# A change to a kernel

A Trainium2 kernel in raw Bass. Each change is traced through the code before it is run; then its result is given, and at the end why.

## The inputs

The reference program's inputs, by name, type and shape:

~~~text
L0_attn_x: float32 [4, 1024, 128]
L0_attn_Wqkv: float32 [128, 384]
L0_attn_Wo: float32 [128, 128]
L0_attn_conv_w: float32 [128, 7]
L0_ffn_gate_W: float32 [128, 8]
L0_ffn_W1: float32 [8, 128, 64]
L0_ffn_b1: float32 [8, 64]
L0_ffn_W2: float32 [8, 64, 128]
L0_ffn_b2: float32 [8, 128]
L0_ffn_Ws1: float32 [128, 64]
L0_ffn_bs1: float32 [64]
L0_ffn_Ws2: float32 [64, 128]
L0_ffn_bs2: float32 [128]
L0_ffn_route_scale: float32 []
~~~

## The kernel

This version passes the check below. Parts that the changes do not touch are left out, as marked.

~~~python
from contextlib import ExitStack
import numpy as np
import concourse.bass as bass
from concourse import mybir
F32 = mybir.dt.float32
BF16 = mybir.dt.bfloat16
ALU = mybir.AluOpType
ACT = mybir.ActivationFunctionType
AX_X = mybir.AxisListType.X
P = 128
HEADS = 8
HD = P // HEADS
TAPS = 7
EXPERTS = 8
HID = 64
T = 1024
NT = T // P
HALF = 512
TPH = HALF // P
# ... lines 20 to 34 left out
TERM_BUFS = 4
WARM_UP = 28
FILL_SUM = 12
FILL_FRONT = 5
CH = 5
N_DMA = 16
N_SHIFT_DMA = 16 * 2 * len(SHIFTS)
N_PSA_FULL, N_PSA_FREE = 16, 14
PSA_V_TOK, PSA_FK_TOK, PSA_SCORES, PSA_SCORES_T, PSA_X, PSA_K, PSA_Q, PSA_V = range(8)
PSA_AHEAD = 2 * 4
# ... lines 45 to 56 stand in the diff
    return upto(b, N_PSA_FULL, PSA_AHEAD + 2 * use + half + 1)
def psF_bank(u, use):
    return upto(u, N_FRONT + N_HIDDEN, use) % 2
def freed(b, use, half):
    return upto(b, N_PSA_FREE, PSA_AHEAD + 2 * (use - (use > PSA_SCORES_T)) + half + 1)
class Chain:
    def __init__(self, sem, per_batch):
        self.sem, self.per_batch = sem, per_batch
    def start(self, eng, b):
        self.eng, self.b, self.n = eng, b, 0
    def __call__(self, ins):
        self.n += 1
        ins.then_inc(self.sem, 1)
        self.eng.wait_ge(self.sem, upto(self.b, self.per_batch, self.n))
    def done(self):
        assert self.n == self.per_batch, (self.n, self.per_batch)
def block_kernel(nc, x, Wqkv, Wo, conv_w, gate_W, W1, b1, W2, b2, Ws1, bs1, Ws2, bs2, route_scale, out):
    B = x.shape[0]
    x_tok = x.rearrange("b (j p) c -> b p j c", p=P)
    out_tok = out.rearrange("b (j p) c -> b p j c", p=P)
    with ExitStack() as ctx:
        def sb(name, shape, dt=F32):
            return ctx.enter_context(nc.sbuf_tensor(name, shape, dt))
        def psum(name, shape, dt=F32):
            return ctx.enter_context(nc.psum_tensor(name, shape, dt))
        def sem(name):
# ... lines 83 to 102 stand in the diff
        rscale = sb("rscale", [P, 1])
        row_mean = sb("row_mean", [P, 1 + CH])
        x_in = sb("x_in", [P, NT, P])
# ... lines 106 to 129 left out
        xnT = sb("xnT", [P, T])
        kT = sb("kT", [P, PRE + T])
        vT = sb("vT", [P, VPRE + T])
        qT = sb("qT", [P, T])
        kexp, fkT = sb("kexp", [P, T]), sb("fkT", [P, T])
        qexp, fqT = sb("qexp", [P, T]), sb("fqT", [P, T])
        ksum = sb("ksum", [P, 1])
        kv = sb("kv", [P, P])
        prods = sb("prods", [P, 2 * QUADS, T])
        convT = sb("convT", [P, T])
        tapT = sb("tapT", [P, T])
        space = prods[:].rearrange("p a t -> p (a t)")
        n_terms = TERM_BUFS * NV * P
        terms = space[:, 0:n_terms].rearrange("p (a m c) -> p a m c", a=TERM_BUFS, m=NV)
        low_terms = space[:, n_terms:n_terms + T].rearrange("p (j c) -> p j c", c=P)
        hT = space[:, n_terms + T:n_terms + 2 * T]
# ... lines 146 to 157 stand in the diff
        psG = psum("psG", [P, 2, HALF])
        psH = psum("psH", [P, HALF])
        psY = psum("psY", [P, HALF])
        psF = psum("psF", [P, 2, HALF])
        wqkv_ld, conv_ld, wo_ld, ffn_ld = sem("wqkv_ld"), sem("conv_ld"), sem("wo_ld"), sem("ffn_ld")
        x_in_ld, x_res_ld, out_stored = sem("x_in_ld"), sem("x_res_ld"), [sem(f"out_stored{h}") for h in range(2)]
        pool_set, zeros_set, consts_ready = sem("pool_set"), sem("zeros_set"), sem("consts_ready")
        ident_ready = sem("ident_ready")
        w_zeroed, w_means, w_centred = sem("w_zeroed"), sem("w_means"), sem("w_centred")
        stats1 = sem("stats1")
        bn_done = sem("bn_done")
        ln1_ready, ln2_ready, ln3_ready, ln4_ready = sem("ln1_ready"), sem("ln2_ready"), sem("ln3_ready"), sem("ln4_ready")
        ln1_step, ln2_step, ln3_step, ln4_step = sem("ln1_step"), sem("ln2_step"), sem("ln3_step"), sem("ln4_step")
        xn_ready, xn_kept = sem("xn_ready"), sem("xn_kept")
        psA_full, psA_free, scores_read = sem("psA_full"), sem("psA_free"), sem("scores_read")
        k_feat, q_feat = sem("k_feat"), sem("q_feat")
        fk_ready, fq_ready = sem("fk_ready"), sem("fq_ready")
        kv_summed, kv_ready = sem("kv_summed"), sem("kv_ready")
        prod_ready, group_summed = sem("prod_ready"), sem("group_summed")
        logit_ready, prob_ready, softmax_step = sem("logit_ready"), sem("prob_ready"), sem("softmax_step")
        v_shifted, low_ready, low_used = sem("v_shifted"), sem("low_ready"), sem("low_used")
        pool_prod_ready = sem("pool_prod_ready")
        terms_ready, terms_summed = sem("terms_ready"), sem("terms_summed")
        conv_step, hT_ready, y_ready, yc_ready = sem("conv_step"), sem("hT_ready"), sem("y_ready"), sem("yc_ready")
# ... lines 182 to 190 stand in the diff
        conv_chain = Chain(conv_step, N_CONV_STEPS)
        def bank(tile):
            return tile // TPH, bass.ts(tile % TPH, P)
        def product(eng, s, q):
            off = TERMS[SLOTS * q + s]
            t0 = HALF if off == 512 else 0
            return eng.tensor_tensor(prods[:, QUADS * (s % 2) + q, t0:T], qT[:, t0:T],
                                     kT[:, PRE - off + t0:PRE - off + T], ALU.mult)
        def x2_of(u):
            return x2[:] if u < 2 * B - 2 else qexp[:].rearrange("p (j c) -> p j c", c=P)
# ... lines 201 to 207 stand in the diff
            if u < 2 * B - 2:
                return psF[:, psF_bank(u, N_FRONT + c), :]
            return (psF[:, 0, :], psF[:, 1, :], psY[:], psA[:, 0, :])[LAST_BANKS[last_chunk(u, c)]]
        def outputs(u):
            if u < 2 * B - 3:
                return psG[:, 0, :] if u % 2 else psY[:]
            return psY[:] if u == 2 * B - 1 else psA[:, u % 2, :]
        def output_tile(u, n):
            return (psH if u == 2 * B - 1 and n >= TPH // 2 else outputs(u))[:, bass.ts(n, P)]
# ... lines 217 to 223 stand in the diff
            sp.dma_start(x_in[:], x_tok[0]).then_inc(x_in_ld, 16)
            sp.dma_start(wqkv[:], Wqkv).then_inc(wqkv_ld, 16)
            sp.dma_start(cw[:], conv_w).then_inc(conv_ld, 16)
            sp.dma_start(wo[:], Wo).then_inc(wo_ld, 16)
            sp.dma_start(x_res[:], x_tok[0]).then_inc(x_res_ld, 16)
# ... lines 229 to 240 stand in the diff
            sp.dma_start(rscale[:], route_scale.rearrange("(a n) -> a n", a=1).to_broadcast([P, 1])).then_inc(ffn_ld, 16)
            def load_next(b):
                sp.wait_ge(xn_ready, upto(b, NT, NT))
                sp.dma_start(x_in[:], x_tok[b + 1]).then_inc(x_in_ld, 16)
            def load_residual(b):
                sp.wait_ge(x2_ready, upto(b, NT, 0))
                sp.dma_start(x_res[:], x_tok[b]).then_inc(x_res_ld, 16)
            def shift_v(b):
                sp.wait_ge(psA_free, freed(b, PSA_V_TOK, 1))
                for n, off in enumerate(SHIFTS):
                    sp.dma_start(v_shift[off:P, n], v_tok[0:P - off]).then_inc(v_shifted, 16)
                    sp.dma_start(v_shift[0:off, n, 1:NT], v_tok[P - off:P, 0:NT - 1]).then_inc(v_shifted, 16)
            def store(u):
                for part in end_parts(u):
                    sp.wait_ge(out_ready[u % 2], upto(u // 2, TPH, part[-1] + 1))
                    tiles = slice(u % 2 * TPH + part[0], u % 2 * TPH + part[-1] + 1)
                    sp.dma_start(out_tok[u // 2][:, tiles], y_out[:, tiles]).then_inc(out_stored[u % 2], 16)
# ... lines 258 to 266 left out
                if b:
                    store(2 * b - 2)
# ... lines 269 to 275 stand in the diff
            nc.gpsimd.memset(ident[:], 0.0)
            nc.gpsimd.memset(head_sel[:], 1.0)
            nc.gpsimd.memset(head_mask[:], 1.0)
            nc.gpsimd.memset(slot_sel[:], 0.0)
            nc.gpsimd.memset(gate_sel[:], 0.0)
            nc.gpsimd.memset(mask[:], 0.0).then_inc(pool_set, 1)
            pool.wait_ge(pool_set, 1)
            nc.gpsimd.affine_select(out=ident[:], in_=ident[:], compare_op=ALU.not_equal, fill=1.0, base=0,
                                    pattern=[[-1, P]], channel_multiplier=1).then_inc(ident_ready, 1)
            def constants():
                nc.gpsimd.affine_select(out=head_sel[:], in_=head_sel[:], compare_op=ALU.is_ge, fill=0.0, base=0,
                                        pattern=[[-HD, HEADS]], channel_multiplier=1)
                v = head_mask[:].rearrange("p (h d) -> p h d", h=HEADS)
                nc.gpsimd.affine_select(out=v, in_=v, compare_op=ALU.is_ge, fill=0.0, base=0,
                                        pattern=[[-HD, HEADS], [0, HD]], channel_multiplier=1).then_inc(pool_set, 1)
                pool.wait_ge(pool_set, 2)
                nc.gpsimd.affine_select(out=head_sel[:], in_=head_sel[:], compare_op=ALU.is_ge, fill=0.0, base=HD - 1,
                                        pattern=[[HD, HEADS]], channel_multiplier=-1)
                nc.gpsimd.affine_select(out=v, in_=v, compare_op=ALU.is_ge, fill=0.0, base=HD - 1,
                                        pattern=[[HD, HEADS], [0, HD]], channel_multiplier=-1).then_inc(pool_set, 1)
                pool.wait_ge(pool_set, 3)
# ... lines 297 to 300 left out
            def more_constants():
                for m, off in enumerate(TERMS):
# ... lines 303 to 305 left out
                    else:
                        nc.gpsimd.affine_select(out=v, in_=v, compare_op=ALU.is_ge, fill=-BIG, base=-off,
                                                pattern=[[P, NT], [0, HEADS]], channel_multiplier=1)
                for n, off in enumerate(SHIFTS):
# ... lines 310 to 321 stand in the diff
                pool.wait_ge(step, value)
                return nc.gpsimd.tensor_tensor(rstd[:, cols], var[:, cols], neg_half[:, cols], ALU.pow)
            def ln1(b):
# ... lines 325 to 327 left out
                nc.gpsimd.tensor_scalar(neg_mean[:, b % 3, :], mv[:, :, 0], -1.0, 0.0, ALU.mult, ALU.add)
                rstd_of(var1, mv[:, :, 1], 1.0, rstd1, ln1_step, upto(b, 2, 1), slice(0, NT)).then_inc(ln1_step, 1)
                pool.wait_ge(ln1_step, upto(b, 2, 2))
                nc.gpsimd.tensor_tensor(nmr1[:], neg_mean[:, b % 3, :], rstd1[:], ALU.mult).then_inc(ln1_ready, 1)
# ... lines 332 to 341 left out
            def conv_start(b):
# ... lines 343 to 348 left out
                conv_chain(nc.gpsimd.tensor_scalar(convT[:], vT[:, VPRE:VPRE + T], cw[:, TAPS - 1:TAPS], 0.0,
                                                   ALU.mult, ALU.add))
# ... lines 351 to 360 left out
            def ln3(u):
# ... lines 362 to 365 left out
                nc.gpsimd.tensor_tensor(nmr3[:, cols], neg_mean[:, u // 2 % 3, cols], rstd3[:, cols],
                                        ALU.mult).then_inc(ln3_ready, 1)
# ... lines 368 to 383 left out
            for b in range(B + 1):
                attn, ffn, more = b < B, b >= 1, b < B - 1
# ... lines 386 to 415 left out
        def _(act):
            def copy(dst, src):
                return nc.scalar.activation(dst, src, ACT.Copy)
            def evacuate(b, use, half, dst):
                act.wait_ge(psA_full, filled(b, use, half))
                copy(dst, psA[:, half, :]).then_inc(psA_free, 1)
# ... lines 422 to 428 left out
            def keep_normed(b):
                act.wait_ge(yc_ready, upto(b, 2, 0))
                copy(xn_res[:], xn[:]).then_inc(xn_kept, 1)
# ... lines 432 to 444 left out
            def features(b):
                act.wait_ge(psA_free, freed(b - 1, PSA_Q, 1))
                nc.scalar.activation(kexp[:], kT[:, PRE:PRE + T], ACT.Exp)
                nc.scalar.activation(fkT[:], kT[:, PRE:PRE + T], ACT.Relu).then_inc(k_feat, 1)
# ... lines 449 to 458 left out
            def scores(b):
                for half in range(2):
                    evacuate(b, PSA_SCORES, half, scoresT[:, bass.ts(half, HALF)])
# ... lines 462 to 466 left out
            def half_cols(u):
                return bass.ts(u % 2, HALF)
# ... lines 469 to 473 left out
            def norm3_squares(u):
                for n, j in enumerate(unit_tiles(u)):
                    act.wait_ge(x2_ready, upto(u, TPH, n + 1))
                    last = nc.scalar.activation(squares[:, j, :], x2_of(u)[:, j, :], ACT.Square,
                                                bias=neg_mean[:, u // 2 % 3, j:j + 1], accum_out=ss3[:, j:j + 1])
                last.then_inc(ss3_ready, 1)
            def normalise3(u):
                act.wait_ge(ln3_ready, u + 1)
                for j in unit_tiles(u):
                    last = nc.scalar.activation(xn3[:, j, :], x2_of(u)[:, j, :], ACT.Identity, bias=nmr3[:, j:j + 1],
                                                scale=rstd3[:, j:j + 1])
                last.then_inc(xn3_ready, 1)
# ... lines 486 to 495 stand in the diff
                                     ACT.Exp, scale=-1.0).then_inc(front_free, 1)
            def hidden(u, chunks):
                if u == 0:
# ... lines 499 to 515 stand in the diff
                for i, part in enumerate(end_parts(u)):
                    act.wait_ge(experts_summed, u + 1 + i)
                    for n in part:
# ... lines 519 to 522 left out
            def scale_outputs(u):
# ... lines 524 to 526 left out
                for j in range(TPH):
                    last = nc.scalar.activation(y_out[:, j, :], outputs(u)[:, bass.ts(j, P)], ACT.Copy,
# ... lines 529 to 536 left out
            for b in range(B + 1):
                attn, ffn, more = b < B, b >= 1, b < B - 1
                u0, u1 = 2 * b - 2, 2 * b - 1
                if attn:
                    if b == 0:
                        token_major_v(b)
                    if b == 0:
                        token_major_fk(b)
# ... lines 545 to 551 stand in the diff
                        hidden(u0, range(0, 2))
                    if more and b:
                        normalise1(b + 1, range(0, TPH))
                    scores(b)
                    if more:
# ... lines 557 to 570 stand in the diff
                    if ffn:
                        hidden(u1, range(0, 2))
                    if ffn:
                        norm4(u0)
                    if more:
                        evacuate_q(b + 1)
# ... lines 577 to 585 stand in the diff
                    norm2(2 * b)
                    if not more:
# ... lines 588 to 591 left out
                    if more:
                        evacuate_v(b + 1)
                    if more:
# ... lines 595 to 599 left out
                        if ffn:
                            norm4(u1)
# ... lines 602 to 618 stand in the diff
                    norm4(u1)
        @block.vector
        def _(dve):
            nc.vector.memset(w1[:, 4 * P:5 * P], 0.0).then_inc(w_zeroed, 1)
            nc.vector.memset(w2[:, 4, :], 0.0).then_inc(w_zeroed, 1)
            nc.vector.memset(hid[0:32, 4, :], 1.0)
            nc.vector.memset(hid[32:HID, 4, :], 0.0)
            nc.vector.memset(ksum_sel[:], 0.0).then_inc(zeros_set, 1)
            def stats(b):
# ... lines 628 to 632 left out
                for j in range(NT):
                    last = nc.vector.bn_aggr(mv[:, j, :], bn[:, j, :])
# ... lines 635 to 641 stand in the diff
                nc.vector.tensor_reduce(row_mean[:, 1:1 + CH], w2[:], AX_X, ALU.add).then_inc(w_means, 1)
                dve.wait_ge(w_means, 1)
                nc.vector.tensor_scalar(row_mean[:], row_mean[:], 1.0 / P, None, ALU.mult).then_inc(w_means, 1)
                dve.wait_ge(w_means, 2)
                nc.vector.tensor_scalar(wo[:], wo[:], row_mean[:, 0:1], None, ALU.subtract)
                nc.vector.tensor_tensor(w2[:], w2[:], row_mean[:, 1:1 + CH].unsqueeze(2).to_broadcast([P, CH, P]),
                                        ALU.subtract).then_inc(w_centred, 1)
# ... lines 649 to 665 left out
            def linear_state(b, beside):
                dve.wait_ge(fk_ready, upto(b, 1, 1))
                nc.vector.tensor_scalar(ksum_sel[:, 16:16 + HEADS], head_sel[:], ksum[:], None, ALU.mult)
                beside(0)
                dve.wait_ge(kv_summed, upto(b, 1, 1))
                nc.vector.tensor_tensor(kv[:], psY[:, 0:P], head_mask[:], ALU.mult).then_inc(kv_ready, 1)
                beside(1)
            def softmax_logits(b):
# ... lines 674 to 687 left out
                nc.vector.tensor_tensor(logit[:], logit[:], top[:].unsqueeze(2).to_broadcast([P, NT, NM, HEADS]),
                                        ALU.subtract).then_inc(logit_ready, 1)
# ... lines 690 to 706 left out
            def weigh(b, j, beside):
# ... lines 708 to 712 left out
                def term(m0, m1, src):
                    w = wgt[:, j, m0:m1, :].unsqueeze(3).to_broadcast([P, m1 - m0, HEADS, HD])
                    dst = terms[:, j % TERM_BUFS, m0:m1, :].rearrange("p m (h d) -> p m h d", d=HD)
                    return nc.vector.tensor_tensor(dst, src.rearrange("p m (h d) -> p m h d", d=HD), w, ALU.mult)
# ... lines 717 to 726 left out
            def add_conv(b, half):
                dve.wait_ge(terms_summed, upto(b, NT, TPH * (half + 1)))
                dve.wait_ge(conv_step, upto(b, N_CONV_STEPS, N_CONV_STEPS))
                cols = bass.ts(half, HALF)
                nc.vector.tensor_tensor(hT[:, cols], psH[:], convT[:, cols], ALU.add).then_inc(hT_ready, 1)
            def add_normed(b, half):
                dve.wait_ge(y_ready, upto(b, 2, half + 1))
                dve.wait_ge(xn_kept, upto(b, 1, 1))
                tiles = slice(half * TPH, (half + 1) * TPH)
                nc.vector.tensor_tensor(yc[:, tiles, :], psY[:].rearrange("p (j c) -> p j c", c=P),
                                        xn_res[:, tiles, :], ALU.add).then_inc(yc_ready, 1)
            def residual(u, beside=lambda n: None):
# ... lines 739 to 743 left out
                for j in range(half * TPH, (half + 1) * TPH):
                    nc.vector.scalar_tensor_tensor(out=x2_of(u)[:, j, :], in0=yc[:, j, :], scalar=rstd2[:, j:j + 1],
                                                   in1=x_res[:, j, :], op0=ALU.mult, op1=ALU.add).then_inc(x2_ready, 1)
# ... lines 747 to 761 stand in the diff
                        ins = ts(den_, gexp[:], 1.0, None, ALU.add)
                    elif n == 1:
                        ins = rec(sig, den_)
                    elif n == 2:
                        ins = ts(score, sig, rscale[:], None, ALU.mult)
                    elif n == 3:
                        ins = red(m1, score, AX_X, ALU.max)
                    elif n == 4:
                        ins = tt(eq, score, spread(m1), ALU.is_equal)
                    elif n == 5:
                        ins = tt(cand, eq, first_pref[:], ALU.mult)
                    elif n == 6:
                        ins = red(c1, cand, AX_X, ALU.max)
                    elif n == 7:
                        ins = tt(one1, cand, spread(c1), ALU.is_equal)
                    elif n == 8:
                        ins = nc.vector.scalar_tensor_tensor(out=rest, in0=one1, scalar=-BIG, in1=score,
                                                             op0=ALU.mult, op1=ALU.add)
                    elif n == 9:
                        ins = red(m2, rest, AX_X, ALU.max)
                    elif n == 10:
                        ins = tt(eq, rest, spread(m2), ALU.is_equal)
                    elif n == 11:
                        ins = tt(cand, eq, first_pref[:], ALU.mult)
                    elif n == 12:
                        ins = red(c2, cand, AX_X, ALU.max)
                    elif n == 13:
                        ins = tt(one2, cand, spread(c2), ALU.is_equal)
                    elif n == 14:
                        ins = tt(both, one1, one2, ALU.add)
                    elif n == 15:
                        ins = tt(both, both, score, ALU.mult)
                    elif n == 16:
# ... lines 795 to 814 stand in the diff
                for c in chunks:
                    dve.wait_ge(gate_spread, upto(u, 4, c + 1))
                    if u >= 2 * B - 2:
                        dve.wait_ge(hidden_free, upto(u, N_HIDDEN, c + 1))
                    nc.vector.tensor_tensor(hid[:, c, cols], hid[:, c, cols], psG[:, c % 2, :],
                                            ALU.mult).then_inc(gated, 1)
            def finish(u):
                if u >= 2:
                    dve.wait_ge(out_stored[u % 2], upto(u // 2, N_DMA, 0))
                for i, part in enumerate(end_parts(u)):
                    dve.wait_ge(ln4_ready, u + 1 + i)
                    for n in part:
                        j = u % 2 * TPH + n
                        nc.vector.scalar_tensor_tensor(out=y_out[:, j, :], in0=output_tile(u, n), scalar=rstd4[:, j:j + 1],
                                                       in1=x2_of(u)[:, j, :], op0=ALU.mult,
# ... lines 830 to 833 left out
            for b in range(B + 1):
                attn, ffn, more = b < B, b >= 1, b < B - 1
                u0, u1 = 2 * b - 2, 2 * b - 1
                if attn:
# ... lines 838 to 841 left out
                    if more:
# ... lines 843 to 847 left out
                def gate_step_of(u, first):
                    def beside(n):
                        if attn and ffn:
                            gates(u, (first + n,))
                    return beside
                if attn and not more:
# ... lines 854 to 856 left out
                if ffn:
                    residual(u1)
                if more:
                    products(b, 2, gate_step_of(u0, 0))
                if attn:
                    linear_state(b, gate_step_of(u0, 2 if more else 0))
# ... lines 863 to 869 stand in the diff
                    softmax_weights(b)
                    weigh_low(b)
# ... lines 872 to 878 stand in the diff
                                gate_hidden(u1, range(j - 5, j - 3))
                        if j == TPH:
# ... lines 881 to 884 left out
                    add_conv(b, 1)
                    if more:
# ... lines 887 to 893 stand in the diff
                        gate_hidden(u0, (c,))
                        done = step
                    gates(u1, range(done, N_GATE_STEPS))
# ... lines 897 to 901 left out
        def _(pe):
            def claim_psA(b, use, half):
                if use == PSA_X:
                    if b >= 0:
                        pe.wait_ge(scores_read, upto(b, 2, half + 1))
                elif use == PSA_V_TOK:
                    pe.wait_ge(psA_free, freed(b - 1, PSA_V, half))
                else:
                    pe.wait_ge(psA_free, freed(b, use - 1, half))
            def turn(b, use, src, later_half=None):
                for j in range(NT):
# ... lines 913 to 915 left out
                    if j % TPH == 0:
                        claim_psA(b, use, h)
                    ins = pe.transpose(psA[:, h, cols], src(j), ident[:])
                    if j % TPH == TPH - 1:
                        ins.then_inc(psA_full, 1)
            def project(b, use, part):
                for half in range(2):
                    claim_psA(b, use, half)
                    pe.matmul(psA[:, half, :], wqkv[:, bass.ts(part, P)], xnT[:, bass.ts(half, HALF)],
# ... lines 925 to 939 left out
            def linear_state(b, first):
                if not first:
                    pe.wait_ge(yc_ready, upto(b, 2, 0))
                pe.wait_ge(psA_free, freed(b, PSA_FK_TOK, 1))
                for j in range(NT):
                    ins = pe.matmul(psY[:, 0:P], fk_tok[:, j, :], v_tok[:, j, :], start=(j == 0), stop=(j == NT - 1))
                ins.then_inc(kv_summed, 1)
# ... lines 947 to 972 left out
            def low(b):
# ... lines 974 to 976 left out
                for j in range(NT):
                    dst = (psY if j // TPH else psH)[:, bass.ts(j % TPH, P)]
                    ins = pe.matmul(dst, fqT[:, bass.ts(j, P)], kv[:], start=True, stop=True)
                ins.then_inc(low_ready, 1)
            def sum_terms(b, j):
# ... lines 982 to 986 left out
                dst = psH[:, bass.ts(j % TPH, P)]
                pe.matmul(dst, low_terms[:, j, :], ident[:], is_transpose=True, start=True, stop=False)
                live = [m for m in range(NV) if TERMS[m] < P or TERMS[m] // P <= j]
                for m in live:
                    ins = pe.matmul(dst, terms[:, j % TERM_BUFS, m, :], ident[:], is_transpose=True,
                                    start=False, stop=(m == live[-1]))
                ins.then_inc(terms_summed, 1)
            def output(b, half):
# ... lines 995 to 997 left out
                elif b:
                    pe.wait_ge(out_scaled, b)
                for j in range(TPH * half, TPH * (half + 1)):
                    ins = pe.matmul(psY[:, bass.ts(j % TPH, P)], hT[:, bass.ts(j, P)], wo[:], start=True, stop=True)
# ... lines 1002 to 1004 left out
            def half_cols(u):
                return bass.ts(u % 2, HALF)
            def turn_x3(u):
                if u == 2 * B - 2:
                    pe.wait_ge(hT_ready, 2 * B)
                elif u == 2 * B - 1:
                    pe.wait_ge(front_free, upto(u, N_FRONT, 0))
                elif u:
                    pe.wait_ge(hidden_free, upto(u, N_HIDDEN, -1))
                pe.wait_ge(xn3_ready, u + 1)
                for n, j in enumerate(unit_tiles(u)):
                    ins = pe.transpose(front(u, X3)[:, bass.ts(n, P)], xn3[:, j, :], ident[:])
                ins.then_inc(front_full, 1)
            def gate_logits(u):
                if u == 2 * B - 2:
                    pe.wait_ge(yc_ready, 2 * B)
# ... lines 1021 to 1032 stand in the diff
                    k = last_chunk(u, c)
                    if k in (2, 3):
                        pe.wait_ge(front_free, upto(u + 1, N_FRONT, 2))
                    elif k > 3:
                        before = max(i for i in range(k) if LAST_BANKS[i] == LAST_BANKS[k])
                        pe.wait_ge(hidden_free, upto(2 * B - 2, N_HIDDEN, before + 1))
# ... lines 1039 to 1045 stand in the diff
                if 0 < u < 2 * B - 1:
                    pe.wait_ge(gated, upto(u, 4, 0))
# ... lines 1048 to 1071 stand in the diff
                        if n == tiles[0] and c < CH - 1:
                            pe.wait_ge(gated, upto(u, 4, c + 1))
                        ins = pe.matmul(output_tile(u, n), hid[:, c, bass.ts(j, P)], w2[:, c, :],
                                        start=(c == CH - 1), stop=(c == CH - 2))
                    if n in [part[-1] for part in end_parts(u)]:
                        ins.then_inc(experts_summed, 1)
            def keep_busy(n, bank=psH):
                for k in range(n):
                    pe.transpose(bank[:, bass.ts(k % TPH, P)], ident[:], ident[:])
            pe.wait_ge(ident_ready, 1)
            keep_busy(WARM_UP, psG[:, 0, :])
# ... lines 1083 to 1087 left out
            for b in range(B + 1):
                attn, ffn, more = b < B, b >= 1, b < B - 1
                u0, u1 = 2 * b - 2, 2 * b - 1
                if attn:
                    if b == 0:
                        token_major_v(b)
                        token_major_fk(b)
                        pe.wait_ge(consts_ready, 1)
# ... lines 1096 to 1105 stand in the diff
                    keep_busy(FILL_SUM)
                    sum_heads(b, 2)
                    if ffn:
# ... lines 1109 to 1115 stand in the diff
                    if ffn:
                        turn_x3(u1)
                        gates_expert_major(u0)
                    if more:
                        turn_x(b + 1)
                    if ffn:
# ... lines 1122 to 1128 stand in the diff
                        hidden(u1, range(0, 2))
                    if b == 0:
                        project_q(b + 1)
                    if ffn:
                        experts_out(u0)
# ... lines 1134 to 1140 stand in the diff
                                spread_gates(u1, range(2 * (j - 5), 2 * (j - 4)))
                        if more:
                            if j == 1 and b:
# ... lines 1144 to 1150 left out
                    if more:
                        token_major_v(b + 1)
                        token_major_fk(b + 1)
                    if ffn:
                        experts_out(u1, range(TPH if more else TPH - 1))
                else:
# ... lines 1157 to 1179 stand in the diff
                    experts_out(u0, (1,))
                    spread_gates(u1, (2,))
                    experts_out(u0, (2,))
# ... lines 1183 to 1203 left out
~~~

## The check

Each version is built for the chip and then run in the instruction-level simulator with its race detector on. The run must end, and the outputs must be finite and agree with the reference within bounds. A version can fail by a data race, a semaphore race, a deadlock, NaN or inf, wrong values, a read of memory that it has not written, or a refusal by the build. The simulator fills memory that was never written with NaN and refuses most reads of bytes that still belong to an earlier tile.

## Change 1, to the kernel above

~~~diff
--- before.py
+++ after.py
@@ -45,12 +45,12 @@
 N_PRODUCTS = (4, 6, 8)
 N_SOFTMAX_STEPS = 5
 N_CONV_STEPS = 2 * TAPS - 1
-N_FRONT = 3
-N_HIDDEN = 4
-X3, C4, LOGITS = range(N_FRONT)
-N_GATE_STEPS = 24
-LAST_BANKS = (0, 1, 2, 3, 0, 1, 2, 0)
-LAST_GATE_STEPS = (12, 15, 18, 21)
+N_FRONT = 2
+N_HIDDEN = CH
+X3, LOGITS = range(N_FRONT)
+N_GATE_STEPS = 19
+LAST_BANKS = (0, 1, 2, 3, 0, 1, 2, 0, 1, 2)
+LAST_GATE_STEPS = (10, 13, 15, 17)
 def upto(b, per_batch, n):
     return b * per_batch + n
 def filled(b, use, half):
@@ -83,20 +83,20 @@
             return ctx.enter_context(nc.semaphore(name))
         ctx.enter_context(nc.allow_non_contiguous_dma(reason="small bias vectors"))
         ident = sb("ident", [P, P])
-        identb = sb("identb", [P, P], BF16)
         head_sel = sb("head_sel", [P, HEADS])
         head_mask = sb("head_mask", [P, P])
         slot_sel = sb("slot_sel", [P, SLOTS, 32])
         ksum_sel = sb("ksum_sel", [P, 32])
         mask = sb("mask", [P, NT, NM, HEADS])
         first_pref = sb("first_pref", [P, TPH, EXPERTS])
-        gate_sel = sb("gate_sel", [24, 4, P], BF16)
+        gate_sel = sb("gate_sel", [EXPERTS, 4, P])
         table_load = sb("table_load", [P, 1])
         neg_half = sb("neg_half", [P, NT])
         wqkv = sb("wqkv", [P, 3 * P])
         wo = sb("wo", [P, P])
         cw = sb("cw", [P, TAPS])
         w1 = sb("w1", [P, CH * P])
+        gw = sb("gw", [P, EXPERTS])
         w2 = sb("w2", [P, CH, P])
         b1c = sb("b1c", [P, 4])
         bs1c = sb("bs1c", [P, 1])
@@ -146,12 +146,10 @@
         scoresT = space[:, 7 * T:8 * T]
         assert n_terms + 2 * T <= 8 * T
         x3T = sb("x3T", [P, T])
-        gate_shared = sb("gate_shared", [P, T])
         gexp = sb("gexp", [P, TPH, EXPERTS])
-        gtmp = [sb(f"gtmp{i}", [P, TPH, EXPERTS]) for i in range(10)]
+        gtmp = [sb(f"gtmp{i}", [P, TPH, EXPERTS]) for i in range(9)]
         gmax = [sb(f"gmax{i}", [P, TPH]) for i in range(6)]
-        gparts = sb("gparts", [P, TPH, 3, EXPERTS], BF16)
-        gT = sb("gT", [24, 2, HALF], BF16)
+        gate_w = sb("gate_w", [P, 2, TPH, EXPERTS])
         hid = sb("hid", [P, CH, T])
         y_out = sb("y_out", [P, NT, P])
         psA = psum("psA", [P, 2, HALF])
@@ -182,9 +180,9 @@
         ss2_ready, x2_ready, ss3_ready, xn3_ready = sem("ss2_ready"), sem("x2_ready"), sem("ss3_ready"), sem("xn3_ready")
         front_full, front_free = sem("front_full"), sem("front_free")
         hidden_full, hidden_free = sem("hidden_full"), sem("hidden_free")
-        gates_turned, shared_ready = sem("gates_turned"), sem("shared_ready")
+        gates_turned, gate_rows_ready = sem("gates_turned"), sem("gate_rows_ready")
         gate_spread, gated = sem("gate_spread"), sem("gated")
-        gate_step, gT_ready, experts_summed = sem("gate_step"), sem("gT_ready"), sem("experts_summed")
+        gate_step, experts_summed = sem("gate_step"), sem("experts_summed")
         ss4_ready, out_scaled = sem("ss4_ready"), sem("out_scaled")
         out_ready = [sem(f"out_ready{h}") for h in range(2)]
         softmax_chain = Chain(softmax_step, N_SOFTMAX_STEPS)
@@ -201,7 +199,7 @@
         def front(u, use):
             if u < 2 * B - 2:
                 return psF[:, psF_bank(u, use), :]
-            return psY[:] if use == C4 else psH[:]
+            return psY[:] if use == LOGITS else psH[:]
         def last_chunk(u, c):
             return N_HIDDEN * (u - (2 * B - 2)) + c
         def hidden_bank(u, c):
@@ -217,7 +215,7 @@
         def end_parts(u):
             return [range(0, TPH // 2), range(TPH // 2, TPH)] if u == 2 * B - 1 else [range(TPH)]
         def turned_gates(u):
-            return (psG[0:24, 1, :] if u < 2 * B - 1 else psH[0:24, :]).bitcast(BF16)[:, 0:HALF]
+            return psG[0:EXPERTS, 1, :] if u < 2 * B - 1 else psH[0:EXPERTS, :]
         block = ctx.enter_context(nc.Block())
         @block.sync
         def _(sp):
@@ -229,12 +227,11 @@
             sp.wait_ge(w_zeroed, 2)
             sp.dma_start(w1[:, 0:EXPERTS * HID].rearrange("d (e h) -> d e h", e=EXPERTS),
                          W1.rearrange("e d h -> d e h")).then_inc(ffn_ld, 16)
-            sp.dma_start(w1[:, 4 * P:4 * P + EXPERTS], gate_W).then_inc(ffn_ld, 16)
+            sp.dma_start(gw[:], gate_W).then_inc(ffn_ld, 16)
             sp.dma_start(w1[:, 4 * P + HID:5 * P], Ws1).then_inc(ffn_ld, 16)
             sp.dma_start(w2[:, 0:4, :], W2.rearrange("(c e) h n -> (e h) c n", e=2)).then_inc(ffn_ld, 16)
-            for part in range(3):
-                sp.dma_start(w2[8 * part:8 * part + 8, 4, :], b2).then_inc(ffn_ld, 16)
-            sp.dma_start(w2[24:25, 4, :], bs2.rearrange("(a n) -> a n", a=1)).then_inc(ffn_ld, 16)
+            sp.dma_start(w2[0:EXPERTS, 4, :], b2).then_inc(ffn_ld, 16)
+            sp.dma_start(w2[EXPERTS:EXPERTS + 1, 4, :], bs2.rearrange("(a n) -> a n", a=1)).then_inc(ffn_ld, 16)
             sp.dma_start(w2[HID:P, 4, :], Ws2).then_inc(ffn_ld, 16)
             sp.dma_start(b1c[:], b1.rearrange("(c e) h -> (e h) c", e=2)).then_inc(ffn_ld, 16)
             sp.dma_start(bs1c[HID:P, :], bs1.rearrange("(h a) -> h a", a=1)).then_inc(ffn_ld, 16)
@@ -269,7 +266,7 @@
             store(2 * B - 1)
             for half in range(2):
                 sp.wait_ge(out_stored[half], upto(B, N_DMA, half * N_DMA))
-        N_FFN_LD = 16 * 12
+        N_FFN_LD = 16 * 10
         @block.gpsimd
         def _(pool):
             nc.gpsimd.memset(neg_half[:], -0.5)
@@ -310,12 +307,9 @@
                     nc.gpsimd.memset(v_shift[0:off, n, 0, :], 0.0)
                 for e in range(EXPERTS):
                     nc.gpsimd.memset(first_pref[:, :, e:e + 1], float(EXPERTS - e))
-                for part in range(3):
-                    v = gate_sel[:].rearrange("r c (a n) -> r c a n", a=2)
-                    nc.gpsimd.affine_select(out=v, in_=v, compare_op=ALU.not_equal, fill=1.0, base=-EXPERTS * part,
-                                            pattern=[[-2, 4], [-1, 2], [0, HID]],
-                                            channel_multiplier=1).then_inc(pool_set, 1)
-                    pool.wait_ge(pool_set, 4 + part)
+                v = gate_sel[:].rearrange("r c (a n) -> r c a n", a=2)
+                nc.gpsimd.affine_select(out=v, in_=v, compare_op=ALU.not_equal, fill=1.0, base=0,
+                                        pattern=[[-2, 4], [-1, 2], [0, HID]], channel_multiplier=1)
                 nc.gpsimd.memset(neg_half[0:1, 0:1], -0.5).then_inc(consts_ready, 1)
             def rstd_of(var, src, scale, rstd, step, value, cols):
                 nc.gpsimd.tensor_scalar(var[:, cols], src, scale, EPS, ALU.mult, ALU.add).then_inc(step, 1)
@@ -486,10 +480,8 @@
             def evacuate_x3(u):
                 act.wait_ge(front_full, upto(u, N_FRONT, 1))
                 copy(x3T[:, half_cols(u)], front(u, X3)).then_inc(front_free, 1)
-            def gate_logits(u):
+            def gate_exps(u):
                 act.wait_ge(front_full, upto(u, N_FRONT, 2))
-                copy(gate_shared[:, half_cols(u)], front(u, C4)).then_inc(front_free, 1)
-                act.wait_ge(front_full, upto(u, N_FRONT, 3))
                 if u:
                     act.wait_ge(gate_step, upto(u - 1, N_GATE_STEPS, 1))
                 nc.scalar.activation(gexp[:], front(u, LOGITS)[:, 0:TPH * EXPERTS].rearrange("p (j e) -> p j e", e=EXPERTS),
@@ -499,17 +491,12 @@
                     act.wait_ge(ffn_ld, N_FFN_LD)
                 for c in chunks:
                     act.wait_ge(hidden_full, upto(u, N_HIDDEN, c + 1))
-                    nc.scalar.activation(hid[:, c, half_cols(u)], hidden_bank(u, c), ACT.Gelu,
-                                         bias=b1c[:, c:c + 1]).then_inc(hidden_free, 1)
-            def shared_hidden(u):
-                nc.scalar.activation(hid[HID:P, 4, half_cols(u)], gate_shared[HID:P, half_cols(u)], ACT.Gelu,
-                                     bias=bs1c[HID:P, :]).then_inc(shared_ready, 1)
-            def gates_expert_major(u):
+                    rows, bias = (slice(HID, P), bs1c) if c == CH - 1 else (slice(0, P), b1c[:, c:c + 1])
+                    nc.scalar.activation(hid[rows, c, half_cols(u)], hidden_bank(u, c)[rows, :], ACT.Gelu,
+                                         bias=bias[rows, :]).then_inc(hidden_free, 1)
+            def gate_rows(u):
                 act.wait_ge(gates_turned, u + 1)
-                copy(gT[:, u % 2, :], turned_gates(u)).then_inc(gT_ready, 1)
-            def gate_rows(u):
-                act.wait_ge(gT_ready, u + 1)
-                copy(hid[0:24, 4, half_cols(u)], gT[:, u % 2, :]).then_inc(shared_ready, 1)
+                copy(hid[0:EXPERTS, 4, half_cols(u)], turned_gates(u)).then_inc(gate_rows_ready, 1)
             def norm4(u):
                 if u == 2 * B - 1:
                     act.wait_ge(ln4_step, u - 1)
@@ -545,7 +532,7 @@
                     if ffn:
                         evacuate_x3(u0)
                     if ffn:
-                        gate_logits(u0)
+                        gate_exps(u0)
                     keep_normed(b)
                     if ffn:
                         norm3_squares(u1)
@@ -557,14 +544,12 @@
                         normalise1(b + 1, range(TPH if b else 0, NT))
                     if ffn:
                         normalise3(u1)
-                        hidden(u0, range(2, 4))
-                        shared_hidden(u0)
-                        gates_expert_major(u0)
+                        hidden(u0, range(2, CH))
                         gate_rows(u0)
                         evacuate_x3(u1)
                     exponentials(b)
                     if ffn:
-                        gate_logits(u1)
+                        gate_exps(u1)
                     if more:
                         evacuate_x(b + 1)
                         evacuate_k(b + 1)
@@ -577,9 +562,7 @@
                     if ffn:
                         scale_outputs(u0)
                     if ffn:
-                        hidden(u1, range(2, 4))
-                        shared_hidden(u1)
-                        gates_expert_major(u1)
+                        hidden(u1, range(2, CH))
                         gate_rows(u1)
                     if more:
                         features(b + 1)
@@ -602,17 +585,14 @@
                 else:
                     evacuate_x3(u0)
                     norm3_squares(u1)
-                    gate_logits(u0)
+                    gate_exps(u0)
                     normalise3(u1)
                     evacuate_x3(u1)
-                    gate_logits(u1)
-                    shared_hidden(u0)
-                    gates_expert_major(u0)
-                    hidden(u0, range(0, 4))
+                    gate_exps(u1)
+                    hidden(u0, range(0, 3))
                     gate_rows(u0)
-                    hidden(u1, range(0, 4))
-                    gates_expert_major(u1)
-                    shared_hidden(u1)
+                    hidden(u0, range(3, CH))
+                    hidden(u1, range(0, CH))
                     gate_rows(u1)
                     norm4(u0 - 1)
                     norm4(u0)
@@ -635,7 +615,6 @@
                 last.then_inc(stats1, 1)
             def centre_weights():
                 dve.wait_ge(consts_ready, 1)
-                nc.vector.tensor_copy(identb[:], ident[:])
                 dve.wait_ge(wo_ld, 16)
                 nc.vector.tensor_reduce(row_mean[:, 0:1], wo[:], AX_X, ALU.add)
                 dve.wait_ge(ffn_ld, N_FFN_LD)
@@ -747,15 +726,15 @@
                     beside(j % TPH)
             def gates(u, steps):
                 bc = [P, TPH, EXPERTS]
-                den_, sig, score, eq, cand, one1, rest, one2, both, g = (t[:] for t in gtmp)
+                den_, sig, score, eq, cand, one1, rest, one2, both = (t[:] for t in gtmp)
                 m1, c1, m2, c2, msum, mrec = (t[:] for t in gmax)
                 tt, ts, red = nc.vector.tensor_tensor, nc.vector.tensor_scalar, nc.vector.tensor_reduce
-                rec, copy = nc.vector.reciprocal, nc.vector.tensor_copy
+                rec = nc.vector.reciprocal
                 def spread(t):
                     return t.unsqueeze(2).to_broadcast(bc)
                 for n in steps:
                     if n == 0:
-                        dve.wait_ge(front_free, upto(u, N_FRONT, 3))
+                        dve.wait_ge(front_free, upto(u, N_FRONT, 2))
                     if n or u:
                         dve.wait_ge(gate_step, upto(u, N_GATE_STEPS, n))
                     if n == 0:
@@ -795,20 +774,8 @@
                         ins = tt(msum, m1, m2, ALU.add)
                     elif n == 17:
                         ins = rec(mrec, msum)
-                    elif n == 18:
-                        ins = tt(g, both, spread(mrec), ALU.mult)
-                    elif n == 19:
-                        if u:
-                            dve.wait_ge(gates_turned, u)
-                        ins = copy(gparts[:, :, 0, :], g)
-                    elif n == 20:
-                        ins = tt(rest, g, gparts[:, :, 0, :], ALU.subtract)
-                    elif n == 21:
-                        ins = copy(gparts[:, :, 1, :], rest)
-                    elif n == 22:
-                        ins = tt(cand, rest, gparts[:, :, 1, :], ALU.subtract)
                     else:
-                        ins = copy(gparts[:, :, 2, :], cand)
+                        ins = tt(gate_w[:, u % 2], both, spread(mrec), ALU.mult)
                     ins.then_inc(gate_step, 1)
             def gate_hidden(u, chunks):
                 cols = bass.ts(u % 2, HALF)
@@ -863,7 +830,7 @@
                     if b == 0:
                         dve.wait_ge(consts_ready, 2)
                     if ffn:
-                        gates(u0, range(4 if more else 2, 24))
+                        gates(u0, range(4 if more else 2, N_GATE_STEPS))
                     softmax_logits(b)
                     if ffn:
                         gate_hidden(u0, range(0, 4))
@@ -872,7 +839,8 @@
                     for j in range(NT):
                         def two_gate_steps(n):
                             if ffn and j < TPH:
-                                gates(u1, range(2 * (3 * j + n), 2 * (3 * j + n + 1)))
+                                first = 2 * (3 * j + n)
+                                gates(u1, range(first, min(first + 2, N_GATE_STEPS)))
                         weigh(b, j, two_gate_steps)
                         if ffn:
                             if j in (5, 7):
@@ -887,7 +855,7 @@
                         key_features(b + 1)
                     add_normed(b, 1)
                 else:
-                    gates(u0, range(0, 24))
+                    gates(u0, range(0, N_GATE_STEPS))
                     done = 0
                     for c, step in enumerate(LAST_GATE_STEPS):
                         gates(u1, range(done, step))
@@ -1021,12 +989,9 @@
                 elif u < 2 * B - 2 and u:
                     pe.wait_ge(hidden_free, upto(u, N_HIDDEN, 0))
                 pe.wait_ge(front_free, upto(u, N_FRONT, 1))
-                pe.matmul(front(u, C4), w1[:, 4 * P:5 * P], x3T[:, half_cols(u)], start=True, stop=True).then_inc(front_full, 1)
-            def turn_logits(u):
-                pe.wait_ge(front_free, upto(u, N_FRONT, 2))
                 for n, j in enumerate(unit_tiles(u)):
-                    ins = pe.transpose(front(u, LOGITS)[:, bass.ts(n, EXPERTS)], gate_shared[0:EXPERTS, bass.ts(j, P)],
-                                       ident[0:EXPERTS, 0:EXPERTS])
+                    ins = pe.matmul(front(u, LOGITS)[:, bass.ts(n, EXPERTS)], x3T[:, bass.ts(j, P)], gw[:],
+                                    start=True, stop=True)
                 ins.then_inc(front_full, 1)
             def hidden(u, chunks):
                 for c in chunks:
@@ -1039,7 +1004,7 @@
                     elif c >= 2 or k >= 0:
                         pe.wait_ge(hidden_free, upto(u, N_HIDDEN, c - 1))
                     else:
-                        pe.wait_ge(front_free, upto(u, N_FRONT, c + 2))
+                        pe.wait_ge(front_free, upto(u, N_FRONT, c + 1))
                     pe.matmul(hidden_bank(u, c), w1[:, bass.ts(c, P)], x3T[:, half_cols(u)],
                               start=True, stop=True).then_inc(hidden_full, 1)
             def gates_expert_major(u):
@@ -1048,24 +1013,25 @@
                 pe.wait_ge(gate_step, upto(u, N_GATE_STEPS, N_GATE_STEPS))
                 dst = turned_gates(u)
                 for n in range(TPH):
-                    ins = pe.transpose(dst[:, bass.ts(n, P)], gparts[:, n].rearrange("p a e -> p (a e)"), identb[:])
+                    ins = pe.transpose(dst[:, bass.ts(n, P)], gate_w[:, u % 2, n, :], ident[:])
                 ins.then_inc(gates_turned, 1)
             def spread_gates(u, chunks):
                 for c in chunks:
                     if c == 0 and u % 2 == 0 and 0 < u < 2 * B - 2:
                         pe.wait_ge(out_ready[1], upto(u // 2, TPH, 0))
                     if c < 2:
-                        pe.wait_ge(gT_ready, u + 1)
+                        pe.wait_ge(gate_rows_ready, u + 1)
                     if c >= 2 or u == 2 * B - 1:
                         pe.wait_ge(gated, upto(u, 4, c - 1))
-                    pe.matmul(psG[:, c % 2, :], gate_sel[:, c, :], gT[:, u % 2, :], start=True, stop=True).then_inc(gate_spread, 1)
+                    pe.matmul(psG[:, c % 2, :], gate_sel[:, c, :], hid[0:EXPERTS, 4, half_cols(u)],
+                              start=True, stop=True).then_inc(gate_spread, 1)
             def experts_out(u, tiles=range(TPH)):
                 if u >= 2 * B - 3:
                     pe.wait_ge(scores_read, 2 * B)
                 elif u % 2 == 0:
                     pe.wait_ge(low_used, u // 2 + 2)
-                pe.wait_ge(hidden_free, upto(u, N_HIDDEN, 4))
-                pe.wait_ge(shared_ready, upto(u, 2, 2))
+                pe.wait_ge(hidden_free, upto(u, N_HIDDEN, CH))
+                pe.wait_ge(gate_rows_ready, u + 1)
                 for n in tiles:
                     j = u % 2 * TPH + n
                     for c in (CH - 1, *range(CH - 1)):
@@ -1096,10 +1062,9 @@
                     sum_heads(b, 0)
                     if ffn:
                         turn_x3(u0)
+                    linear_state(b, b == 0)
+                    if ffn:
                         gate_logits(u0)
-                    linear_state(b, b == 0)
-                    if ffn:
-                        turn_logits(u0)
                     sum_heads(b, 1)
                     if ffn:
                         hidden(u0, range(0, 2))
@@ -1109,7 +1074,7 @@
                         hidden(u0, (2,))
                     turn_scores(b)
                     if ffn:
-                        hidden(u0, (3,))
+                        hidden(u0, (3, 4))
                     low(b)
                     if b == 0:
                         pe.wait_ge(w_centred, 1)
@@ -1122,7 +1087,6 @@
                         spread_gates(u0, range(0, 2))
                         gate_logits(u1)
                         spread_gates(u0, range(2, 4))
-                        turn_logits(u1)
                     if more:
                         project_k(b + 1)
                     if ffn:
@@ -1134,7 +1098,7 @@
                     for j in range(NT):
                         if ffn:
                             if j == 2:
-                                hidden(u1, range(2, 4))
+                                hidden(u1, range(2, CH))
                             if j == 4:
                                 gates_expert_major(u1)
                             if j in (5, 6):
@@ -1157,23 +1121,20 @@
                     spare = psA[:, 0, :]
                     turn_x3(u0)
                     experts_out(u0 - 1, range(TPH - 1, TPH))
+                    keep_busy(FILL_FRONT, spare)
                     gate_logits(u0)
-                    keep_busy(FILL_FRONT, spare)
-                    turn_logits(u0)
                     hidden(u0, range(0, 2))
                     turn_x3(u1)
                     keep_busy(FILL_FRONT, spare)
                     gate_logits(u1)
-                    keep_busy(FILL_FRONT, spare)
-                    turn_logits(u1)
-                    hidden(u0, range(2, 4))
+                    hidden(u0, range(2, CH))
                     gates_expert_major(u0)
                     spread_gates(u0, range(0, 2))
                     hidden(u1, (0,))
                     spread_gates(u0, (2,))
                     hidden(u1, (1,))
                     spread_gates(u0, (3,))
-                    hidden(u1, range(2, 4))
+                    hidden(u1, range(2, CH))
                     gates_expert_major(u1)
                     experts_out(u0, (0,))
                     spread_gates(u1, range(0, 2))
~~~

### Trace

1. The diff, hunk by hunk.
   - Constants: `N_FRONT` 3 to 2, `N_HIDDEN` 4 to 5, `N_GATE_STEPS` 24 to 19, new `LAST_BANKS` (10 entries) and `LAST_GATE_STEPS`.
   - SBUF: `identb`, `gate_shared`, `gparts`, `gT` and one `gtmp` go; `gw` [128,8] and `gate_w` [128,2,4,8] come; `gate_sel` becomes fp32 on 8 rows.
   - Semaphores: `shared_ready` and `gT_ready` go, `gate_rows_ready` comes.
   - Banks: the last units' LOGITS use psY; `turned_gates` is fp32 on 8 rows.
   - SP: 10 FFN loads. Pool: one `gate_sel` select.
   - ACT: `gate_exps`, five hidden chunks, `gate_rows` straight into `hid`.
   - DVE: gate step 18 writes `gate_w`; the `gates_turned` wait goes.
   - PE: logits by direct matmul, fp32 gate transposes and spread, moved calls, new waits.

2. Loads. The list is W1, gw, Ws1, W2, b2, bs2, Ws2, b1c, bs1c, rscale: 10, so `N_FFN_LD = 16 * 10` matches. Who orders `gw` before PE's read? DVE waits for all of `ffn_ld` before raising `w_centred`; PE does `pe.wait_ge(w_centred, 1)` at b = 0, and the first `gate_logits` is at b = 1. Closed. Space shrinks.

3. Row layout of chunk 4. `w2[:,4]` has rows 0-7 b2, row 8 bs2, rows 64-127 Ws2, the rest zero (centring leaves zero at zero). `hid[0:32,4]` is 1.0 and only rows 0-7 are overwritten, so row 8 multiplies bs2 by 1 and rows 9-31 meet zeros. `w1` columns 512-575 stay zero and Ws1 sits in 576-639, so the outputs land in PSUM rows 64-127. ACT reads exactly `slice(HID, P)` with `bs1c[HID:P]`. All start at partition 64. Values agree.

4. `gate_sel`: the select fills 1 where r - 2c - a = 0, i.e. expert r = 2c + a, as W2's row layout needs. Its in-place input, the memset, was waited for by `pool_set` >= 1. Is its completion covered by the `consts_ready` on the later `neg_half[0:1,0:1]` memset? The Trainium skill's GPSIMD page warns that Pool cores run on independently, but rows 0-7 and row 0 both belong to core 0, so the same core finishes them in turn. DVE waits `consts_ready` >= 2 at b = 0, and PE follows it through DVE's results. No printed line waits for `pool_set` above 3. Closed.

5. psF rotation. The bank is (7u + use) % 2, with X3 = 0, LOGITS = 1 and hidden 2..6.
   - `turn_x3(u)` reuses the bank of (u-1, chunk 3): count 5(u-1)+4 = 5u-1, its wait.
   - `gate_logits(u)` reuses chunk 4's bank: 5u, its wait, plus `front_free` 2u+1 for x3T.
   - Chunk 0 needs X3 freed (2u+1), chunk 1 needs LOGITS freed (2u+2): `c + 1` gives both. Chunks 2, 3, 4 wait for 5u+1, 5u+2, 5u+3, the chunk two before. Exact.

   `matmul(..., x3T tile, gw)` gives [128 tokens, 8] in fp32; each slice is complete with `start=True`, so bit clearing harms nothing.

6. Last units, k = 5(u-(2B-2))+c. k=0 is psF0, whose prior use is unit 2B-3 chunk 3: wait 5(2B-2)-1, right. k=1 is psF1, prior chunk 4: 5(2B-2), right. k=2 (psY) and k=3 (psA0) wait for both units' fronts, so LOGITS(u1) has left psY. k=4 shares psF0 with 0; k=5 psF1 with 1; k=6 psY with 2; k=7 psF0 with 4; k=8 psF1 with 5; k=9 psY with 6. The `max(...)` expression yields each. LOGITS(u0) in psY waits `yc_ready` 2B; LOGITS(u1) waits `front_free` 2u1+1, which includes LOGITS(u0). `turn_x3(u1)` into psH waits 2u1. `experts_out(u0)` in psA0 and `experts_out(u1)` in psY/psH wait for all five chunks and the gate rows.

7. Does the last phase lock? ACT: x3(u0), exps(u0), x3(u1), exps(u1), hidden u0 0-2, `gate_rows(u0)`. PE issues u0 chunks 2-4 before `gates_expert_major(u0)`; chunk 4 needs only k=0 freed, which ACT does first. PE then spreads; u1 chunk 2 (k=7) needs k=4 freed, which ACT does after `gate_rows(u0)`. DVE takes u1's steps to 10, 13, 15, 17 between products with spread chunks 0-3, then 17-18; PE has issued those spreads before asking for u1's gates. ACT's `gate_rows(u1)` follows all hidden chunks. No cycle.

8. Gates on DVE. Nine names unpack nine `gtmp`. Steps 0-17 keep their old dependencies and step 18 is the `else`. The weigh loop: j=3, n=0 gives `range(18, 19)`; n=1 gives `range(20, 19)`, empty. Total 19. Can step 18 of u+2 overwrite `gate_w[:, u%2]` while PE transposes u? The removed wait suggests so, but DVE runs `gate_hidden(u)` first, which waits on `gate_spread`, raised after those transposes; the TensorE page states that matmuls complete in program order. `gexp` is guarded by step 0 at 19(u-1)+1.

9. `hid` rows 0-7. ACT writes after `gates_turned`; PE's spread waits `gate_rows_ready` u+1. K=8 fp32 operands start at partition 0 on both sides. Rewriting the same half two units later needs `gates_turned` u+3, which PE raises after its reads for u. In steady state `gate_hidden` has no separate wait for ACT's chunks, but `gate_rows` comes after `hidden(u, range(2, CH))` on ACT, so `gate_spread` implies them; at the end, `hidden_free` c+1 is waited for.

10. New stalls on PE. `hidden(u0, (3, 4))` before `low(b)` needs ACT's chunk 2, behind `scores(b)` and `normalise3(u1)`. Could those need `low`? DVE reaches `weigh_low` only after `gate_hidden(u0)`, which already required `turn_x3(u1)` and hence `normalise3(u1)`; the score evacuation depends on earlier `sum_heads`. No cycle through DVE or ACT.
    At j == 2, chunk 4 of u1 needs ACT past `norm4(u0)`, `evacuate_q` and `scale_outputs(u0)`. PE has issued `experts_out(u0)`. The pool's order around `ln4` and the exact place of `project_q` for b > 0 are left out (`if j == 1 and b:` stands before j = 2). DVE's weighs j = 0..3 have four term buffers, so they need no sum from a blocked PE. Nothing printed closes a cycle; some doubt stays.

11. Weighing. The riskiest new access is DVE's rewrite of `gate_w` without a direct wait; `dve.wait_ge(gate_spread, upto(u, 4, c + 1))` of the earlier unit closes it. The riskiest ordering is PE's extra wait at j == 2, which the printed lines satisfy apart from the unseen pool order. Bank rotation, counts, row layout and values all agree, so the forecast is a pass.

Verdict before the run: it passes the check (chance of passing: 87 in 100).

### Result

The version failed with a data race.

~~~text
RaceCondition: Single-core race (core 0)
READ(kT) without proper synchronization with prior op WRITE(kT) which is Pool instruction #25, but this READ is only synchronized with Pool instructions through #21.
Prior Instruction I-189 :  PL Memset out=[dt.float32@kT_set:[[1536, 128], [1, 512]]] mode=Const constant=0 
Current Instruction I-247 :  PL TensorTensor out=[dt.float32@prods_set+5120:[[8192, 128], [1, 1024]]] in=[dt.float32@qT_set:[[1024, 128], [1, 1024]], dt.float32@kT_set+511:[[1536, 128], [1, 1024]]] op=AluOpType.mult  update:S[pool_prod_ready]++1
~~~

## Trying a fix

The message names two Pool instructions: #25 (I-189) clears columns 0 to 511 of `kT`, and I-247, the multiply that raises `pool_prod_ready`, reads `kT` from column 511, so they share that column. The read is covered only through #21. The memset's line is left out. In the version that passed, `more_constants` gave each `gate_sel` select an increment of `pool_set` and waited for 4, 5 and 6. Those waits likely covered the earlier memset too. The change removed all three, and step 4 looked only at `gate_sel`. `consts_ready` is raised afterwards, but no printed Pool line waits for it. A repair can make Pool wait for the memset or for an instruction after it. The single remaining select can carry increment 4, at the place of the lost waits, ahead of the `neg_half` rewrite, which lost the same cover.

~~~diff
--- before.py
+++ after.py
@@ -310,5 +310,7 @@
                 v = gate_sel[:].rearrange("r c (a n) -> r c a n", a=2)
                 nc.gpsimd.affine_select(out=v, in_=v, compare_op=ALU.not_equal, fill=1.0, base=0,
-                                        pattern=[[-2, 4], [-1, 2], [0, HID]], channel_multiplier=1)
+                                        pattern=[[-2, 4], [-1, 2], [0, HID]],
+                                        channel_multiplier=1).then_inc(pool_set, 1)
+                pool.wait_ge(pool_set, 4)
                 nc.gpsimd.memset(neg_half[0:1, 0:1], -0.5).then_inc(consts_ready, 1)
             def rstd_of(var, src, scale, rstd, step, value, cols):
~~~

The earlier increments give 3, so the select makes `pool_set` 4 and the wait can be met by Pool's own earlier work. It should cover the `kT` memset as the first of the three old waits did, and the other padding before it. No space or bank changes. The risks are that the left-out memset stands elsewhere, or that this early race hid a later fault in the reordered PE work, such as the added wait at j == 2. Chance of passing: 86 in 100.

The patched version passed the check.

The run confirms that a Pool wait at this place puts the `kT` memset before the read, and that no later fault was hidden; the patched version was not run on a chip. The position of the left-out memset was a guess, marked "likely", which the pass bears out. The patch cures the fault with one ordering edge. It gives up one part of the change, the select without a wait. The try was wrong that the `neg_half` rewrite lost its cover: `nc.gpsimd.memset(neg_half[:], -0.5)` is issued before Pool's wait for `pool_set` 1, and the change keeps that wait.

## Why change 1 failed

The rule comes from the message: the checker wants synchronization between a Pool write and a later Pool read of the same bytes, even though one engine issues both. Before the change, Pool's waits on its own `pool_set` increments gave that order as a side effect of chaining the selects.

The Trainium skill's GPSIMD page asks for a wait where a different core wrote the partitions. Here both operands cover 128 partitions from partition 0, so each core reads only what it wrote. By that page a core starts its next instruction once it has finished its share of the last, so its warning about different cores does not reach this pair. The added wait is a real ordering, but the need for it is shown only by the check; neither version was run on a chip.

The trace in hindsight. Step 4 went wrong. It examined the removed waits only for `gate_sel` and closed with "No printed line waits for `pool_set` above 3." The observation holds for the printed lines; the fault was to close the step on it, as if the waits served only the three chained selects. The printed code gave hints of another user: `product(eng, s, q)` takes an engine and reads `kT[:, PRE - off + t0:PRE - off + T]`, `pool_prod_ready` suggests that Pool makes some products, and `kT` is wider than T by `PRE`, so something had to set its pad. Its same-core argument asked only whether `consts_ready` covers `gate_sel` for the other engines; the message does not touch that question, and the argument says nothing of Pool's own later reads of `kT`. Step 11 inherits the gap: it names the rewrite of `gate_w` as the riskiest access and forecasts a pass. Step 1 listed "one `gate_sel` select" and left out the removed increments and waits. The bank counts in steps 5 and 6 recount correctly.

To carry over. When a change deletes a semaphore wait of Pool, ACT or DVE on itself, list every earlier instruction of that engine which the wait also covered, and find for each a remaining wait or an explicit drain that covers it, before the bytes it wrote are read or written again or those it read are written, not only for the chain the wait appeared to serve.
